# A change to a kernel

A Trainium2 kernel in raw Bass. Each change is traced through the code before it is run; then its result is given, and at the end why.

## The inputs

From the reference program:

~~~python
kernel_name = 'mk_decoder_postln_d1_seqx_r8_68d850'
~~~

The reference program's inputs, by name, type and shape:

~~~text
x: float32 [64, 64, 128]
ctx_768: float32 [64, 64, 96]
L0_attn_g1: float32 [128]
L0_attn_Wq: float32 [1024, 128]
L0_attn_Wkv: float32 [128, 128]
L0_attn_Wout: float32 [128, 1024]
L0_attn_g2: float32 [128]
L0_xattn_Wq: float32 [128, 1024]
L0_xattn_Wk: float32 [96, 1024]
L0_xattn_Wv: float32 [96, 1024]
L0_xattn_Wo: float32 [1024, 128]
L0_xattn_bo: float32 [128]
L0_ffn_Wr: float32 [8, 128]
L0_ffn_br: float32 [8]
L0_ffn_Wl1: float32 [8, 128, 512]
L0_ffn_bl1: float32 [8, 512]
L0_ffn_Wl2: float32 [8, 256, 128]
L0_ffn_bl2: float32 [8, 128]
L0_ffn_biases_N: float32 [8]
~~~

## The kernel

This version passes the check below. Parts that the changes do not touch are left out, as marked.

~~~python
from contextlib import ExitStack
import concourse.bass as bass
from concourse import mybir
F32 = mybir.dt.float32
F32R = mybir.dt.float32r
BF16 = mybir.dt.bfloat16
ALU = mybir.AluOpType
ACT = mybir.ActivationFunctionType
AX = mybir.AxisListType
P = 128
D = 128
SEQ = 64
PB = P // SEQ
HEADS = 16
DH = 64
NBLK = HEADS * DH // P
HBLK = NBLK // 2
EPS = 1e-5
FUTURE = -32768.0
def later(t, n):
    return t >= n if isinstance(t, int) else True
def decoder(nc, x, ctxT, g1, wqT, wkvT, woutT, g2, xwq, xwk, xwv, xwo, bo, wrT, br, wl1, bl1, wl2, bl2, bN, out):
    TOK = x.shape[0]
    T = TOK // P
    CD = ctxT.shape[0]
    NE = wrT.shape[1]
    HID = wl2.shape[2] * P
    NH = HID // P
    GT = 4
    G = T // GT
    GN = GT * P
    W = NBLK * P
    HW = W // 2
    ctx = ExitStack()
    with ctx:
        def sb(name, shape, dt=F32):
            return ctx.enter_context(nc.sbuf_tensor(name, shape, dt))
        def sem(name):
            return ctx.enter_context(nc.semaphore(name))
        bank = [ctx.enter_context(nc.psum_tensor(f"bank{i}", [P, 512], F32)) for i in range(8)]
        ident = sb("ident", [P, P])
# ... lines 42 to 56 left out
        wout_sb = sb("wout_sb", [P, NBLK, D])
        xwq_sb = sb("xwq_sb", [P, W])
        xwk_sb = sb("xwk_sb", [CD, W])
        xwv_hi, xwv_lo = sb("xwv_hi", [CD, W], F32R), sb("xwv_lo", [CD, W], F32R)
        xwo_sb = sb("xwo_sb", [P, NBLK, D])
        wr_sb = sb("wr_sb", [P, NE])
        wl1_hi, wl1_lo = sb("wl1_hi", [P, NE, 2 * HID], F32R), sb("wl1_lo", [P, NE, 2 * HID], F32R)
        wl2_sb = sb("wl2_sb", [P, NE, NH, D])
        bl1_sb = sb("bl1_sb", [P, NE, 2 * NH])
        bl2_sb = sb("bl2_sb", [NE, D])
        X = sb("X", [P, T, D])
# ... lines 68 to 72 left out
        xs = sb("xs", [P, 2, D])
# ... lines 74 to 76 left out
        xT = sb("xT", [P, 2, P])
        xT_hi, xT_lo = sb("xT_hi", [P, 2, P], F32R), sb("xT_lo", [P, 2, P], F32R)
        wide = sb("wide", [P, W + DH])
# ... lines 80 to 84 left out
        QT = sb("QT", [P, 2, NBLK, P])
        KBD = sb("KBD", [P, 2, PB, NBLK, P])
        VBD = sb("VBD", [P, 2, PB, NBLK, P])
        PR = sb("PR", [P, 2, W])
        PT = sb("PT", [P, W])
        OT = sb("OT", [P, NBLK, P])
        L = sb("L", [P, HEADS])
        rL = sb("rL", [P, 2, HEADS])
# ... lines 93 to 104 left out
        cT_hi, cT_lo = sb("cT_hi", [CD, 2, P], F32R), sb("cT_lo", [CD, 2, P], F32R)
# ... lines 106 to 110 left out
        fT = sb("fT", [P, 2, GN])
        fT_hi, fT_lo = sb("fT_hi", [P, 2, GN], F32R), sb("fT_lo", [P, 2, GN], F32R)
        sg = sb("sg", [P, 2, GN])
        gT = sb("gT", [P, 2, NH, GN])
        sc = sb("sc", [P, GT, NE])
        scb = sb("scb", [P, GT, NE])
        top = sb("top", [P, GT, 8])
# ... lines 118 to 128 left out
        fmv = sb("fmv", [P, GT, 2])
        fve = sb("fve", [P, GT])
        frs = sb("frs", [P, GT])
        yo = sb("yo", [P, 2, GT, D])
        block = ctx.enter_context(nc.Block())
        x_first, x_rest = sem("x_first"), sem("x_rest")
        w_self, w_cross, w_ffn = sem("w_self"), sem("w_cross"), sem("w_ffn")
        staged, split, consts = sem("staged"), sem("split"), sem("consts")
        zeroed = sem("zeroed")
        slices = []
        for c in range(2):
            slices.append((wqT[:, c * HW:(c + 1) * HW], P, wq_hi[:, c * HW:(c + 1) * HW], wq_lo[:, c * HW:(c + 1) * HW]))
        for c in range(2):
            slices.append((xwv[:, c * HW:(c + 1) * HW], CD, xwv_hi[:, c * HW:(c + 1) * HW],
                           xwv_lo[:, c * HW:(c + 1) * HW]))
        for n in range(NE):
            slices.append((wl1[:, n, :], P, wl1_hi[:, n, :], wl1_lo[:, n, :]))
        SELF_SPLITS, CROSS_SPLITS, ALL_SPLITS = 2, 4, len(slices)
        a = {n: sem("a_" + n) for n in (
            "stats", "aggr", "var", "rstd", "xn", "xT_ps", "xT", "xhi", "xlo", "kv", "q", "sq", "vS", "v", "ssq", "pow",
            "cap", "qn", "kn", "knT", "kbd", "qT_ps", "qT", "s", "exp", "sum", "rl", "norm", "pT_ps", "pT",
            "o", "oT", "y", "yS", "y1", "y2", "y3", "yrstd", "yn", "yr", "z1", "z2", "z3", "zrstd", "x1")}
        b = {n: sem("b_" + n) for n in (
            "ctx", "chi", "clo", "xs", "xT_ps", "xT", "q", "qT", "k", "kbd", "v", "vbd0", "vbd1", "s", "max", "sub", "exp",
            "zero", "sum", "rl", "pT_ps", "pT", "pv", "on", "oT_ps", "oT", "y", "r", "rb", "z1", "z2", "z3", "zrstd", "x2")}
        f = {n: sem("f_" + n) for n in (
            "xs", "xT_ps", "xT", "xhi", "xlo", "sc_ps", "sc", "scb", "top", "topi", "topf", "sel1", "sel", "smax",
            "sh", "ex", "exs", "es", "er", "ew", "ewT_ps", "ewT", "bias", "init", "w1", "silu", "g", "w2", "acc",
            "st", "mv", "ve", "rstd", "yo", "out")}
        def pipeline(eng, body, first, last):
            for i in range(first):
                body(i, i % 2)
            with eng.Fori(first // 2, T // 2 - 1) as j:
                body(2 * j, 0)
                body(2 * j + 1, 1)
            for i in range(T - 2, last + 1):
                body(i, i % 2)
        A_FIRST, B_FIRST = 6, 4
# ... lines 167 to 174 left out
        def dve_wait(sem_, value):
            nc.vector.wait_ge(sem_, value)
            nc.vector.tensor_copy(seen[:, 1:2], seen[:, 0:1])
        def pool_copy(dst, src):
            one = ones[:, :]
            if len(src.shape) == 3:
                one = one.unsqueeze(2)
            return nc.gpsimd.tensor_tensor(dst, src, one.broadcast_to(list(src.shape)), ALU.mult)
        def b_vbd(copy, eng, t, p, c):
            eng.wait_ge(b["v"], 2 * t + c + 1)
            if later(t, 2):
                eng.wait_ge(b["pv"], 2 * (t - 2) + c + 1)
            for s in range(PB):
                for h in range(2):
                    v = copy(VBD[h * DH:(h + 1) * DH, p, s, c * HBLK:(c + 1) * HBLK, h * DH:(h + 1) * DH],
                             bank[2 + c][s * SEQ:(s + 1) * SEQ, :].rearrange("k (a h d) -> k a h d", a=HBLK, h=2)
                             [:, :, h, :])
            v.then_inc(b["vbd1" if c else "vbd0"], 1)
        def stage_of(fn, i, p, back):
            t = i - back
            if isinstance(t, int) and not 0 <= t < T:
                return
            fn(t, (p - back) % 2)
# ... lines 198 to 214 left out
        def _(pool):
# ... lines 216 to 229 left out
            for h in range(PB):
                pool.wait_ge(consts, 8 + h)
                c = causal[h * SEQ:(h + 1) * SEQ, :, :]
                nc.gpsimd.affine_select(out=c, in_=c, compare_op=ALU.is_ge, fill=FUTURE, base=0,
                                        pattern=[[0, HEADS // 2], [-1, SEQ]], channel_multiplier=1)\
                  .then_inc(consts, 1)
            pool.wait_ge(consts, 8 + PB)
            nc.gpsimd.affine_select(out=ident_b[:, :], in_=ident_b[:, :], compare_op=ALU.is_equal, fill=0.0, base=0,
                                    pattern=[[-1, P]], channel_multiplier=1).then_inc(consts, 1)
            nc.gpsimd.dma_start(xwq_sb[:, :], xwq).then_inc(w_cross, 16)
            nc.gpsimd.dma_start(xwk_sb[:, :], xwk).then_inc(w_cross, 16)
            nc.gpsimd.dma_start(xwo_sb[:, :, :], xwo).then_inc(w_cross, 16)
            nc.gpsimd.dma_start(bo_sb[:, :], bo.partition_broadcast(P)).then_inc(w_cross, 16)
            nc.gpsimd.dma_start(wr_sb[:, :], wrT).then_inc(w_ffn, 16)
            nc.gpsimd.dma_start(br_sb[:, :], br.partition_broadcast(P)).then_inc(w_ffn, 16)
            nc.gpsimd.dma_start(bN_sb[:, :], bN.partition_broadcast(P)).then_inc(w_ffn, 16)
            nc.gpsimd.dma_start(wl2_sb[:, :, :, :], wl2).then_inc(w_ffn, 16)
            nc.gpsimd.dma_start(bl1_sb[:, :, :], bl1).then_inc(w_ffn, 16)
            nc.gpsimd.dma_start(bl2_sb[:, :], bl2).then_inc(w_ffn, 16)
            pool.wait_ge(consts, 11)
            def ln_in(t, p):
                pool.wait_ge(a["var"], t + 1)
                nc.gpsimd.tensor_tensor(rs[:, p, :], ve[:, p, :], mhalf[:, 0:1], ALU.pow).then_inc(a["rstd"], 1)
# ... lines 253 to 267 left out
                nc.gpsimd.tensor_tensor(rs3[:, :], ve3[:, :], mhalf[:, 0:1], ALU.pow).then_inc(a["zrstd"], 1)
            def body(i, p):
                if isinstance(i, int) and i == 0:
                    ln_in(0, 0)
                stage_of(ln_in, i, p, -1)
                stage_of(y_rstd, i, p, 4)
                stage_of(norms, i, p, 0)
                stage_of(z_rstd, i, p, 4)
                stage_of(weights, i, p, 1)
            pipeline(pool, body, A_FIRST, T + 3)
            def fetch(t, p):
                pool.wait_ge(a["x1"], t + 1)
                if later(t, 2):
                    pool.wait_ge(b["xT_ps"], t - 1)
                pool_copy(xs[:, p, :], X[:, bass.ds(t, 1), :].rearrange("q a d -> q (a d)"))\
                  .then_inc(b["xs"], 1)
            def cross_tail(t, p):
                pool.wait_ge(b["z3"], t + 1)
                nc.gpsimd.tensor_tensor(rs3[:, :], ve3[:, :], mhalf[:, 0:1], ALU.pow).then_inc(b["zrstd"], 1)
            def cross(i, p):
                if isinstance(i, int) and i == 0:
                    fetch(0, 0)
                stage_of(fetch, i, p, -1)
                stage_of(cross_tail, i, p, 3)
            pipeline(pool, cross, B_FIRST, T + 2)
            def group_front(g, p):
                pool.wait_ge(b["x2"], GT * (g + 1))
                if later(g, 1):
                    pool.wait_ge(f["xT_ps"], g)
                pool_copy(xg[:, :, :], X[:, bass.ds(g * GT, GT), :]).then_inc(f["xs"], 1)
                pool.wait_ge(f["sh"], g + 1)
                nc.gpsimd.tensor_tensor(ex[:, :, :].rearrange("p a b -> p (a b)"), euler[:, 0:GT * NE],
                                        sh[:, :, :].rearrange("p a b -> p (a b)"), ALU.pow).then_inc(f["ex"], 1)
# ... lines 301 to 312 left out
        def _(act):
            def x_T(t, p):
                act.wait_ge(a["xT_ps"], t + 1)
                if later(t, 2):
                    act.wait_ge(a["q"], 2 * (t - 1))
                    act.wait_ge(a["xlo"], t - 1)
                nc.scalar.activation(xT[:, p, :], bank[0][:, 0:P], ACT.Copy, scale=g1_sb[:, 0:1]).then_inc(a["xT"], 1)
                act.wait_ge(a["xT"], t + 1)
                nc.scalar.activation(xT_hi[:, p, :], xT[:, p, :], ACT.Copy).then_inc(a["xhi"], 1)
# ... lines 322 to 391 left out
            def bx_T(t, p):
                act.wait_ge(b["xT_ps"], t + 1)
                if later(t, 2):
                    act.wait_ge(b["q"], 2 * (t - 1))
                nc.scalar.activation(xT[:, p, :], bank[0][:, 0:P], ACT.Copy).then_inc(b["xT"], 1)
            def c_hi(t, p):
                act.wait_ge(b["ctx"], 16 * (t + 1))
                if later(t, 2):
                    act.wait_ge(b["v"], 2 * (t - 1))
                nc.scalar.activation(cT_hi[:, p, :], cT[:, p, :], ACT.Copy).then_inc(b["chi"], 1)
            def load_ctx(t, p):
                if later(t, 1):
                    act.wait_ge(b["ctx"], 16 * t)
                if later(t, 2):
                    act.wait_ge(b["k"], 2 * (t - 1))
                    act.wait_ge(b["chi"], t - 1)
                    act.wait_ge(b["clo"], t - 1)
                act.dma_start(cT[:, p, :], ctxT[:, bass.ds(t * P, P)]).then_inc(b["ctx"], 16)
            def b_q(t, p, c):
                if later(t, 2):
                    act.wait_ge(b["s"], 2 * (t - 1))
                act.wait_ge(b["q"], 2 * t + c + 1)
                nc.scalar.activation(QT[:, p, c * HBLK:(c + 1) * HBLK, :].rearrange("d a q -> d (a q)"),
                                     bank[2 + c][:, :], ACT.Copy).then_inc(b["qT"], 1)
            def b_k(t, p, c):
                act.wait_ge(b["k"], 2 * t + c + 1)
                for h in range(2):
                    r = slice(h * DH, (h + 1) * DH)
                    k = nc.scalar.activation(KBD[r, p, :, c * HBLK:(c + 1) * HBLK, r],
                                             bank[2 + c][r, :].rearrange("d (a s k) -> d s a k", a=HBLK, s=PB),
                                             ACT.Copy)
                k.then_inc(b["kbd"], 1)
            def b_exp(t, p, c):
                act.wait_ge(b["sub"], 2 * t + c + 1)
                v = PR[:, p, c * HW:(c + 1) * HW]
                nc.scalar.activation(v, v, ACT.Exp, scale=DH ** -0.5).then_inc(b["exp"], 1)
            def b_oT(t, p):
                if later(t, 1):
                    act.wait_ge(b["y"], t)
                for c in range(2):
                    act.wait_ge(b["oT_ps"], 2 * t + c + 1)
                    nc.scalar.activation(OT[:, c * HBLK:(c + 1) * HBLK, :].rearrange("d a q -> d (a q)"),
                                         bank[4 + c][:, :], ACT.Copy).then_inc(b["oT"], 1)
            def b_pT(t, p):
                if later(t, 1):
                    act.wait_ge(b["pv"], 2 * t)
                for c in range(2):
                    act.wait_ge(b["pT_ps"], 2 * t + c + 1)
                    nc.scalar.activation(PT[:, c * HW:(c + 1) * HW], bank[4 + c][:, :], ACT.Copy)\
                      .then_inc(b["pT"], 1)
            def cross(i, p):
                if isinstance(i, int) and i == 0:
                    load_ctx(1, 1)
                    c_hi(0, 0)
                    bx_T(0, 0)
                stage_of(lambda t, q: b_q(t, q, 0), i, p, 0)
                stage_of(b_oT, i, p, 3)
                stage_of(lambda t, q: b_exp(t, q, 0), i, p, 1)
                stage_of(lambda t, q: b_q(t, q, 1), i, p, 0)
                stage_of(lambda t, q: b_k(t, q, 0), i, p, 0)
                stage_of(lambda t, q: b_exp(t, q, 1), i, p, 1)
                stage_of(b_pT, i, p, 2)
                stage_of(lambda t, q: b_k(t, q, 1), i, p, 0)
                stage_of(bx_T, i, p, -1)
                stage_of(c_hi, i, p, -1)
                stage_of(load_ctx, i, p, -2)
                stage_of(lambda t, q: b_vbd(nc.scalar.copy, act, t, q, 1), i, p, 0)
            pipeline(act, cross, B_FIRST, T + 2)
            act.wait_ge(w_ffn, 96)
            def front_x(g, p):
                act.wait_ge(f["xT_ps"], g + 1)
                if later(g, 2):
                    act.wait_ge(f["sc_ps"], g - 1)
                    act.wait_ge(f["xlo"], g - 1)
                nc.scalar.activation(fT[:, p, :], bank[6][:, :], ACT.Copy).then_inc(f["xT"], 1)
                act.wait_ge(f["xT"], g + 1)
                if later(g, 2):
                    act.wait_ge(f["w1"], 2 * NH * NE * (g - 1))
                nc.scalar.activation(fT_hi[:, p, :], fT[:, p, :], ACT.Copy).then_inc(f["xhi"], 1)
# ... lines 471 to 505 left out
        def _(dve):
            V = nc.vector
# ... lines 508 to 510 left out
            def split_slice(n):
                _, rows, hi, lo = slices[n]
                dve.wait_ge(staged, 16 * (n + 1))
                V.tensor_copy(hi, stage[0:rows, :]).then_inc(split, 1)
                dve.wait_ge(split, 2 * n + 1)
                V.tensor_tensor(lo, stage[0:rows, :], hi.bitcast(F32), ALU.subtract).then_inc(split, 1)
            def ln_a(t, p):
                V.bn_stats(st[:, :], X[:, bass.ds(t, 1), :].rearrange("q a d -> q (a d)")).then_inc(a["stats"], 1)
                dve_wait(a["stats"], t + 1)
                V.bn_aggr(mv[:, p, :], st[:, :]).then_inc(a["aggr"], 1)
                dve.wait_ge(a["aggr"], t + 1)
                V.tensor_scalar(ve[:, p, :], mv[:, p, 1:2], EPS, None, ALU.add).then_inc(a["var"], 1)
# ... lines 523 to 569 left out
                V.tensor_reduce(L[:, :], v, AX.X, ALU.add).then_inc(a["sum"], 1)
# ... lines 571 to 594 left out
                V.tensor_scalar(ve3[:, :], mv3[:, 1:2], EPS, None, ALU.add).then_inc(a["z3"], 1)
# ... lines 596 to 604 left out
            def body(i, p):
# ... lines 606 to 618 left out
                stage_of(x_lo, i, p, -1)
                stage_of(softmax, i, p, 1)
                stage_of(tail_c, i, p, 4)
                if isinstance(i, int) and i < 5:
                    for n in range(SELF_SPLITS + 2 * i, SELF_SPLITS + 2 * i + 2):
                        split_slice(n)
            pipeline(dve, body, A_FIRST, T + 3)
            V.memset(KBD[:, :, :, 1:NBLK, :], 0.0)
            V.memset(VBD[:, :, :, 1:NBLK, :], 0.0).then_inc(b["zero"], 1)
            def c_lo(t, p):
                dve.wait_ge(b["chi"], t + 1)
                if later(t, 2):
                    dve.wait_ge(b["v"], 2 * (t - 1))
                V.tensor_tensor(cT_lo[:, p, :], cT[:, p, :], cT_hi[:, p, :].bitcast(F32), ALU.subtract)\
                 .then_inc(b["clo"], 1)
            def b_max(t, p, c):
                dve.wait_ge(b["s"], 2 * t + c + 1)
                v = bank[6][:, :].rearrange("q (h k) -> q h k", k=SEQ)
                V.tensor_reduce(mx[:, 0:HEADS // 2], v, AX.X, ALU.max).then_inc(b["max"], 1)
                dve.wait_ge(b["max"], 2 * t + c + 1)
                if later(t, 2):
                    dve.wait_ge(b["pT_ps"], 2 * (t - 1))
                V.tensor_tensor(PR[:, p, c * HW:(c + 1) * HW].rearrange("q (h k) -> q h k", k=SEQ), v,
                                mx[:, 0:HEADS // 2].unsqueeze(2).broadcast_to([P, HEADS // 2, SEQ]), ALU.subtract)\
                 .then_inc(b["sub"], 1)
            def b_sum(t, p):
                dve.wait_ge(b["exp"], 2 * (t + 1))
                V.tensor_reduce(L[:, :], PR[:, p, :].rearrange("q (h k) -> q h k", k=SEQ), AX.X, ALU.add)\
                 .then_inc(b["sum"], 1)
                dve.wait_ge(b["sum"], t + 1)
                V.reciprocal(rL[:, p, :], L[:, :]).then_inc(b["rl"], 1)
            def b_on(t, p, c):
                dve.wait_ge(b["pv"], 2 * t + c + 1)
                dve.wait_ge(b["rl"], t + 1)
                if later(t, 1):
                    dve.wait_ge(b["oT_ps"], 2 * t)
                hs = slice(c * HEADS // 2, (c + 1) * HEADS // 2)
                V.tensor_tensor(wide[:, c * HW:(c + 1) * HW].rearrange("q (h d) -> q h d", d=DH),
                                bank[7][:, :].rearrange("q (h d) -> q h d", d=DH),
                                rL[:, p, hs].unsqueeze(2).broadcast_to([P, HEADS // 2, DH]), ALU.mult)\
                 .then_inc(b["on"], 1)
            def b_tail_a(t, p):
                dve.wait_ge(b["y"], t + 1)
                V.tensor_tensor(r1[:, :], bank[1][:, 0:D], X[:, bass.ds(t, 1), :].rearrange("q a d -> q (a d)"),
                                ALU.add).then_inc(b["r"], 1)
                dve.wait_ge(b["r"], t + 1)
                V.tensor_tensor(r2[:, :], r1[:, :], bo_sb[:, :], ALU.add).then_inc(b["rb"], 1)
                dve.wait_ge(b["rb"], t + 1)
                V.bn_stats(st3[:, :], r2[:, :]).then_inc(b["z1"], 1)
                dve_wait(b["z1"], t + 1)
                V.bn_aggr(mv3[:, :], st3[:, :]).then_inc(b["z2"], 1)
                dve.wait_ge(b["z2"], t + 1)
                V.tensor_scalar(ve3[:, :], mv3[:, 1:2], EPS, None, ALU.add).then_inc(b["z3"], 1)
            def b_tail_b(t, p):
                dve.wait_ge(b["zrstd"], t + 1)
                V.tensor_scalar(X[:, bass.ds(t, 1), :].rearrange("q a d -> q (a d)"), r2[:, :], mv3[:, 0:1],
                                rs3[:, :], ALU.subtract, ALU.mult).then_inc(b["x2"], 1)
            dve.wait_ge(w_cross, 64)
            def cross(i, p):
                if isinstance(i, int) and i == 0:
                    c_lo(0, 0)
                stage_of(lambda t, q: b_max(t, q, 0), i, p, 1)
                stage_of(lambda t, q: b_max(t, q, 1), i, p, 1)
                stage_of(b_sum, i, p, 1)
                stage_of(b_tail_a, i, p, 3)
                stage_of(lambda t, q: b_on(t, q, 0), i, p, 2)
                stage_of(lambda t, q: b_vbd(V.tensor_copy, dve, t, q, 0), i, p, 0)
                stage_of(lambda t, q: b_on(t, q, 1), i, p, 2)
                stage_of(b_tail_b, i, p, 3)
                stage_of(c_lo, i, p, -1)
            pipeline(dve, cross, B_FIRST, T + 2)
            dve.wait_ge(w_ffn, 96)
            def front(g, p):
                dve.wait_ge(f["xhi"], g + 1)
                if later(g, 2):
                    dve.wait_ge(f["w1"], 2 * NH * NE * (g - 1))
                V.tensor_tensor(fT_lo[:, p, :], fT[:, p, :], fT_hi[:, p, :].bitcast(F32), ALU.subtract)\
                 .then_inc(f["xlo"], 1)
# ... lines 697 to 811 left out
        def _(pe):
            M = nc.tensor.matmul
            def three(out_, l_hi, l_lo, r_hi, r_lo):
                M(out_, l_hi, r_lo, start=True, stop=False)
                M(out_, l_lo, r_hi, start=False, stop=False)
                return M(out_, l_hi, r_hi, start=False, stop=True)
            def x_T(t, p):
                pe.wait_ge(a["xn"], t + 1)
                if later(t, 4):
                    pe.wait_ge(a["yS"], t - 3)
                elif t:
                    pe.wait_ge(a["xT"], t)
                nc.tensor.transpose(bank[0][:, 0:P], xn[:, p, :], ident[:, :]).then_inc(a["xT_ps"], 1)
# ... lines 825 to 876 left out
            def values(t, p, s):
                pe.wait_ge(a["pT"], 2 * (t + 1))
                pe.wait_ge(a["v"], t + 1)
                if s and isinstance(t, int) and t >= T - 3:
                    pe.wait_ge(a["xT"], T)
                    pe.wait_ge(a["yS"], t)
                elif s:
                    pe.wait_ge(a["xT"], t + 4)
                elif isinstance(t, int) and t == T - 1:
                    pe.wait_ge(a["oT"], 2 * t)
                else:
                    pe.wait_ge(a["kbd"], t + 2)
                M(bank[0 if s else 7][:, :], VBD[:, p, s, 0, :], PT[:, s * HW:(s + 1) * HW], start=True, stop=True)\
                    .then_inc(a["o"], 1)
# ... lines 891 to 895 left out
            pe.wait_ge(consts, 11)
            pe.wait_ge(w_self, 64)
            pe.wait_ge(split, 2 * SELF_SPLITS)
            pe.wait_ge(zeroed, 1)
            def body(i, p):
                if isinstance(i, int) and i == 0:
                    x_T(0, 0)
                stage_of(qkv, i, p, 0)
                stage_of(qk_T, i, p, 1)
                stage_of(project, i, p, 3)
                stage_of(lambda t, q: scores(t, q, 0), i, p, 1)
                stage_of(lambda t, q: p_T(t, q, 0), i, p, 2)
                stage_of(lambda t, q: p_T(t, q, 1), i, p, 2)
                stage_of(x_T, i, p, -1)
                stage_of(lambda t, q: scores(t, q, 1), i, p, 1)
                stage_of(lambda t, q: values(t, q, 0), i, p, 2)
                stage_of(lambda t, q: values(t, q, 1), i, p, 2)
            pipeline(pe, body, A_FIRST, T + 3)
            pe.wait_ge(a["x1"], T)
            pe.wait_ge(w_cross, 64)
            pe.wait_ge(split, 2 * CROSS_SPLITS)
            pe.wait_ge(b["zero"], 1)
            def bx_T(t, p):
                pe.wait_ge(b["xs"], t + 1)
                if later(t, 1):
                    pe.wait_ge(b["xT"], t)
                nc.tensor.transpose(bank[0][:, 0:P], xs[:, p, :], ident[:, :]).then_inc(b["xT_ps"], 1)
            def b_q(t, p, c):
                pe.wait_ge(b["xT"], t + 1)
                if later(t, 1):
                    pe.wait_ge(b["vbd1" if c else "vbd0"], t)
                for k in range(HBLK):
                    blk = c * HBLK + k
                    m = M(bank[2 + c][:, k * P:(k + 1) * P], xwq_sb[:, blk * P:(blk + 1) * P], xT[:, p, :],
                          start=True, stop=True)
                m.then_inc(b["q"], 1)
            def b_k(t, p, c):
                pe.wait_ge(b["ctx"], 16 * (t + 1))
                pe.wait_ge(b["qT"], 2 * t + c + 1)
                for k in range(HBLK):
                    blk = c * HBLK + k
                    m = M(bank[2 + c][:, k * P:(k + 1) * P], xwk_sb[:, blk * P:(blk + 1) * P], cT[:, p, :],
                          start=True, stop=True)
                m.then_inc(b["k"], 1)
            def b_v(t, p, c):
                pe.wait_ge(b["clo"], t + 1)
                pe.wait_ge(b["kbd"], 2 * t + c + 1)
                s = slice(c * HW, (c + 1) * HW)
                three(bank[2 + c][:, :], cT_hi[:, p, :], cT_lo[:, p, :], xwv_hi[:, s], xwv_lo[:, s])\
                    .then_inc(b["v"], 1)
            def b_s(t, p, c):
                pe.wait_ge(b["qT"], 2 * t + c + 1)
                pe.wait_ge(b["kbd"], 2 * t + c + 1)
                if later(t, 1) or c:
                    pe.wait_ge(b["sub"], 2 * t + c)
                for k in range(HBLK):
                    for s in range(PB):
                        m = M(bank[6][s * SEQ:(s + 1) * SEQ, k * P:(k + 1) * P],
                              QT[:, p, c * HBLK + k, s * SEQ:(s + 1) * SEQ], KBD[:, p, s, c * HBLK + k, :],
                              start=True, stop=True)
                m.then_inc(b["s"], 1)
            def b_oT(t, p):
                pe.wait_ge(b["on"], 2 * (t + 1))
                for c in range(2):
                    pe.wait_ge(b["pT"], 2 * t + c + 1)
                    for k in range(HBLK):
                        blk = c * HBLK + k
                        m = nc.tensor.transpose(bank[4 + c][:, k * P:(k + 1) * P], wide[:, blk * P:(blk + 1) * P],
                                                ident[:, :])
                    m.then_inc(b["oT_ps"], 1)
            def b_pT(t, p):
                pe.wait_ge(b["exp"], 2 * (t + 1))
                for c in range(2):
                    if later(t, 1):
                        pe.wait_ge(b["oT"], 2 * (t - 1) + c + 1)
                    for k in range(HBLK):
                        blk = c * HBLK + k
                        m = nc.tensor.transpose(bank[4 + c][:, k * P:(k + 1) * P], PR[:, p, blk * P:(blk + 1) * P],
                                                ident[:, :])
                    m.then_inc(b["pT_ps"], 1)
            def b_y(t, p):
                pe.wait_ge(b["oT"], 2 * (t + 1))
                if later(t, 1):
                    pe.wait_ge(b["r"], t)
                for k in range(NBLK):
                    m = M(bank[1][:, 0:D], OT[:, k, :], xwo_sb[:, k, :], start=(k == 0), stop=(k == NBLK - 1))
                m.then_inc(b["y"], 1)
            def b_pv(t, p, c):
                pe.wait_ge(b["pT"], 2 * t + c + 1)
                pe.wait_ge(b["vbd1" if c else "vbd0"], t + 1)
                if later(t, 1) or c:
                    pe.wait_ge(b["on"], 2 * t + c)
                for k in range(HBLK):
                    for s in range(PB):
                        blk = c * HBLK + k
                        m = M(bank[7][s * SEQ:(s + 1) * SEQ, k * P:(k + 1) * P],
                              PT[:, blk * P + s * SEQ:blk * P + (s + 1) * SEQ], VBD[:, p, s, blk, :],
                              start=True, stop=True)
                m.then_inc(b["pv"], 1)
            def cross(i, p):
                if isinstance(i, int) and i == 0:
                    bx_T(0, 0)
                stage_of(lambda t, q: b_s(t, q, 0), i, p, 1)
                stage_of(lambda t, q: b_q(t, q, 0), i, p, 0)
                stage_of(b_oT, i, p, 3)
                stage_of(lambda t, q: b_q(t, q, 1), i, p, 0)
                stage_of(lambda t, q: b_s(t, q, 1), i, p, 1)
                stage_of(lambda t, q: b_k(t, q, 0), i, p, 0)
                stage_of(b_y, i, p, 3)
                stage_of(b_pT, i, p, 2)
                stage_of(lambda t, q: b_k(t, q, 1), i, p, 0)
                stage_of(bx_T, i, p, -1)
                stage_of(lambda t, q: b_pv(t, q, 0), i, p, 2)
                stage_of(lambda t, q: b_v(t, q, 0), i, p, 0)
                stage_of(lambda t, q: b_pv(t, q, 1), i, p, 2)
                stage_of(lambda t, q: b_v(t, q, 1), i, p, 0)
            pipeline(pe, cross, B_FIRST, T + 2)
            pe.wait_ge(b["x2"], T)
            pe.wait_ge(w_ffn, 96)
            pe.wait_ge(split, 2 * ALL_SPLITS)
            def front_x(g, p):
                pe.wait_ge(f["xs"], g + 1)
                if later(g, 1):
                    pe.wait_ge(f["ewT"], g)
                for tt in range(GT):
                    m = nc.tensor.transpose(bank[6][:, tt * P:(tt + 1) * P], xg[:, tt, :], ident[:, :])
                m.then_inc(f["xT_ps"], 1)
# ... lines 1023 to 1085 left out
def kernel(x, ctx_768, L0_attn_g1, L0_attn_Wq, L0_attn_Wkv, L0_attn_Wout, L0_attn_g2, L0_xattn_Wq, L0_xattn_Wk,
# ... lines 1087 to 1091 left out
    def lay(v, shape=None, order=None):
        v = np.asarray(v)
        if shape is not None:
            v = v.reshape(shape)
        if order is not None:
            v = v.transpose(order)
        return np.ascontiguousarray(v)
    B, S, width = x.shape
    NE, _, H2 = L0_ffn_Wl1.shape
    arrays = {
# ... lines 1102 to 1107 left out
        "g2": lay(L0_attn_g2),
        "xwq": lay(L0_xattn_Wq),
        "xwk": lay(L0_xattn_Wk),
        "xwv": lay(L0_xattn_Wv),
        "xwo": lay(L0_xattn_Wo, (NBLK, P, width), (1, 0, 2)),
        "bo": lay(L0_xattn_bo),
        "wrT": lay(L0_ffn_Wr, None, (1, 0)),
# ... lines 1115 to 1122 left out
    args = [nc.dram_tensor(f"in_{n}", v.shape, F32, kind="ExternalInput").ap() for n, v in arrays.items()]
    out = nc.dram_tensor("out", (B * S, width), F32, kind="ExternalOutput").ap()
# ... lines 1125 to 1128 left out
~~~

## The check

Each version is built for the chip and then run in the instruction-level simulator with its race detector on. The run must end, and the outputs must be finite and agree with the reference within bounds. A version can fail by a data race, a semaphore race, a deadlock, NaN or inf, wrong values, a read of memory that it has not written, or a refusal by the build. The simulator fills memory that was never written with NaN and refuses most reads of bytes that still belong to an earlier tile.

## Change 1, to the kernel above

~~~diff
--- before.py
+++ after.py
@@ -19,7 +19,7 @@
 FUTURE = -32768.0
 def later(t, n):
     return t >= n if isinstance(t, int) else True
-def decoder(nc, x, ctxT, g1, wqT, wkvT, woutT, g2, xwq, xwk, xwv, xwo, bo, wrT, br, wl1, bl1, wl2, bl2, bN, out):
+def decoder(nc, x, ctxT, g1, wqT, wkvT, woutT, g2, xwq, xwk, xwvT, xwo, bo, wrT, br, wl1, bl1, wl2, bl2, bN, out):
     TOK = x.shape[0]
     T = TOK // P
     CD = ctxT.shape[0]
@@ -31,6 +31,8 @@
     GN = GT * P
     W = NBLK * P
     HW = W // 2
+    NVO = HEADS * D // HW
+    HVO = HEADS // NVO
     ctx = ExitStack()
     with ctx:
         def sb(name, shape, dt=F32):
@@ -57,8 +59,11 @@
         wout_sb = sb("wout_sb", [P, NBLK, D])
         xwq_sb = sb("xwq_sb", [P, W])
         xwk_sb = sb("xwk_sb", [CD, W])
-        xwv_hi, xwv_lo = sb("xwv_hi", [CD, W], F32R), sb("xwv_lo", [CD, W], F32R)
-        xwo_sb = sb("xwo_sb", [P, NBLK, D])
+        room = sb("room", [P, 2 * NH * GN])
+        xwvT_sb = room[:, 0:NBLK * CD].rearrange("p (a c) -> p a c", a=NBLK)
+        xwo_sb = room[:, NH * GN:NH * GN + NBLK * D].rearrange("p (a d) -> p a d", a=NBLK)
+        gT = room[:, :].rearrange("p (b a t) -> p b a t", b=2, a=NH)
+        vo_hi, vo_lo = sb("vo_hi", [CD, NVO, HW], F32R), sb("vo_lo", [CD, NVO, HW], F32R)
         wr_sb = sb("wr_sb", [P, NE])
         wl1_hi, wl1_lo = sb("wl1_hi", [P, NE, 2 * HID], F32R), sb("wl1_lo", [P, NE, 2 * HID], F32R)
         wl2_sb = sb("wl2_sb", [P, NE, NH, D])
@@ -111,7 +116,6 @@
         fT = sb("fT", [P, 2, GN])
         fT_hi, fT_lo = sb("fT_hi", [P, 2, GN], F32R), sb("fT_lo", [P, 2, GN], F32R)
         sg = sb("sg", [P, 2, GN])
-        gT = sb("gT", [P, 2, NH, GN])
         sc = sb("sc", [P, GT, NE])
         scb = sb("scb", [P, GT, NE])
         top = sb("top", [P, GT, 8])
@@ -129,28 +133,25 @@
         fmv = sb("fmv", [P, GT, 2])
         fve = sb("fve", [P, GT])
         frs = sb("frs", [P, GT])
-        yo = sb("yo", [P, 2, GT, D])
+        yo = wide[:, 0:2 * GT * D].rearrange("p (b a d) -> p b a d", b=2, a=GT)
         block = ctx.enter_context(nc.Block())
         x_first, x_rest = sem("x_first"), sem("x_rest")
-        w_self, w_cross, w_ffn = sem("w_self"), sem("w_cross"), sem("w_ffn")
+        w_self, w_vo, w_cross, w_ffn = sem("w_self"), sem("w_vo"), sem("w_cross"), sem("w_ffn")
         staged, split, consts = sem("staged"), sem("split"), sem("consts")
         zeroed = sem("zeroed")
         slices = []
         for c in range(2):
             slices.append((wqT[:, c * HW:(c + 1) * HW], P, wq_hi[:, c * HW:(c + 1) * HW], wq_lo[:, c * HW:(c + 1) * HW]))
-        for c in range(2):
-            slices.append((xwv[:, c * HW:(c + 1) * HW], CD, xwv_hi[:, c * HW:(c + 1) * HW],
-                           xwv_lo[:, c * HW:(c + 1) * HW]))
         for n in range(NE):
             slices.append((wl1[:, n, :], P, wl1_hi[:, n, :], wl1_lo[:, n, :]))
-        SELF_SPLITS, CROSS_SPLITS, ALL_SPLITS = 2, 4, len(slices)
+        SELF_SPLITS, ALL_SPLITS = 2, len(slices)
         a = {n: sem("a_" + n) for n in (
             "stats", "aggr", "var", "rstd", "xn", "xT_ps", "xT", "xhi", "xlo", "kv", "q", "sq", "vS", "v", "ssq", "pow",
             "cap", "qn", "kn", "knT", "kbd", "qT_ps", "qT", "s", "exp", "sum", "rl", "norm", "pT_ps", "pT",
             "o", "oT", "y", "yS", "y1", "y2", "y3", "yrstd", "yn", "yr", "z1", "z2", "z3", "zrstd", "x1")}
         b = {n: sem("b_" + n) for n in (
-            "ctx", "chi", "clo", "xs", "xT_ps", "xT", "q", "qT", "k", "kbd", "v", "vbd0", "vbd1", "s", "max", "sub", "exp",
-            "zero", "sum", "rl", "pT_ps", "pT", "pv", "on", "oT_ps", "oT", "y", "r", "rb", "z1", "z2", "z3", "zrstd", "x2")}
+            "ctx", "chi", "clo", "xs", "xT_ps", "xT", "q", "qT", "k", "kbd", "u", "u_act", "u_dve", "vo", "vo_hi", "vo_lo", "norm", "s", "max", "sub", "exp",
+            "zero", "sum", "rl", "pT_ps", "pT", "y", "r", "rb", "z1", "z2", "z3", "zrstd", "x2")}
         f = {n: sem("f_" + n) for n in (
             "xs", "xT_ps", "xT", "xhi", "xlo", "sc_ps", "sc", "scb", "top", "topi", "topf", "sel1", "sel", "smax",
             "sh", "ex", "exs", "es", "er", "ew", "ewT_ps", "ewT", "bias", "init", "w1", "silu", "g", "w2", "acc",
@@ -180,16 +181,18 @@
             if len(src.shape) == 3:
                 one = one.unsqueeze(2)
             return nc.gpsimd.tensor_tensor(dst, src, one.broadcast_to(list(src.shape)), ALU.mult)
-        def b_vbd(copy, eng, t, p, c):
-            eng.wait_ge(b["v"], 2 * t + c + 1)
+        U_BANK = (7, 2, 3, 4)
+        def b_u(copy, eng, t, p, c):
+            eng.wait_ge(b["u"], NVO * t + c + 1)
             if later(t, 2):
-                eng.wait_ge(b["pv"], 2 * (t - 2) + c + 1)
+                eng.wait_ge(b["y"], t - 1)
+            blocks = HVO // 2
             for s in range(PB):
                 for h in range(2):
-                    v = copy(VBD[h * DH:(h + 1) * DH, p, s, c * HBLK:(c + 1) * HBLK, h * DH:(h + 1) * DH],
-                             bank[2 + c][s * SEQ:(s + 1) * SEQ, :].rearrange("k (a h d) -> k a h d", a=HBLK, h=2)
-                             [:, :, h, :])
-            v.then_inc(b["vbd1" if c else "vbd0"], 1)
+                    u = copy(VBD[h * SEQ:(h + 1) * SEQ, p, s, c * blocks:(c + 1) * blocks, :],
+                             bank[U_BANK[c]][s * SEQ:(s + 1) * SEQ, :]
+                             .rearrange("k (a h d) -> k a h d", a=blocks, h=2)[:, :, h, :])
+            u.then_inc(b["u_dve" if c % 2 else "u_act"], 1)
         def stage_of(fn, i, p, back):
             t = i - back
             if isinstance(t, int) and not 0 <= t < T:
@@ -236,9 +239,10 @@
             pool.wait_ge(consts, 8 + PB)
             nc.gpsimd.affine_select(out=ident_b[:, :], in_=ident_b[:, :], compare_op=ALU.is_equal, fill=0.0, base=0,
                                     pattern=[[-1, P]], channel_multiplier=1).then_inc(consts, 1)
+            nc.gpsimd.dma_start(xwvT_sb[:, :, :], xwvT).then_inc(w_vo, 16)
+            nc.gpsimd.dma_start(xwo_sb[:, :, :], xwo).then_inc(w_vo, 16)
             nc.gpsimd.dma_start(xwq_sb[:, :], xwq).then_inc(w_cross, 16)
             nc.gpsimd.dma_start(xwk_sb[:, :], xwk).then_inc(w_cross, 16)
-            nc.gpsimd.dma_start(xwo_sb[:, :, :], xwo).then_inc(w_cross, 16)
             nc.gpsimd.dma_start(bo_sb[:, :], bo.partition_broadcast(P)).then_inc(w_cross, 16)
             nc.gpsimd.dma_start(wr_sb[:, :], wrT).then_inc(w_ffn, 16)
             nc.gpsimd.dma_start(br_sb[:, :], br.partition_broadcast(P)).then_inc(w_ffn, 16)
@@ -281,6 +285,11 @@
                     pool.wait_ge(b["xT_ps"], t - 1)
                 pool_copy(xs[:, p, :], X[:, bass.ds(t, 1), :].rearrange("q a d -> q (a d)"))\
                   .then_inc(b["xs"], 1)
+            def b_weights(t, p):
+                pool.wait_ge(b["rl"], t + 1)
+                v = PR[:, p, :].rearrange("q (h k) -> q h k", k=SEQ)
+                nc.gpsimd.tensor_tensor(v, v, rL[:, p, :].unsqueeze(2).broadcast_to([P, HEADS, SEQ]), ALU.mult)\
+                  .then_inc(b["norm"], 1)
             def cross_tail(t, p):
                 pool.wait_ge(b["z3"], t + 1)
                 nc.gpsimd.tensor_tensor(rs3[:, :], ve3[:, :], mhalf[:, 0:1], ALU.pow).then_inc(b["zrstd"], 1)
@@ -289,6 +298,7 @@
                     fetch(0, 0)
                 stage_of(fetch, i, p, -1)
                 stage_of(cross_tail, i, p, 3)
+                stage_of(b_weights, i, p, 1)
             pipeline(pool, cross, B_FIRST, T + 2)
             def group_front(g, p):
                 pool.wait_ge(b["x2"], GT * (g + 1))
@@ -397,7 +407,7 @@
             def c_hi(t, p):
                 act.wait_ge(b["ctx"], 16 * (t + 1))
                 if later(t, 2):
-                    act.wait_ge(b["v"], 2 * (t - 1))
+                    act.wait_ge(b["u"], NVO * (t - 1))
                 nc.scalar.activation(cT_hi[:, p, :], cT[:, p, :], ACT.Copy).then_inc(b["chi"], 1)
             def load_ctx(t, p):
                 if later(t, 1):
@@ -425,16 +435,9 @@
                 act.wait_ge(b["sub"], 2 * t + c + 1)
                 v = PR[:, p, c * HW:(c + 1) * HW]
                 nc.scalar.activation(v, v, ACT.Exp, scale=DH ** -0.5).then_inc(b["exp"], 1)
-            def b_oT(t, p):
+            def b_pT(t, p):
                 if later(t, 1):
                     act.wait_ge(b["y"], t)
-                for c in range(2):
-                    act.wait_ge(b["oT_ps"], 2 * t + c + 1)
-                    nc.scalar.activation(OT[:, c * HBLK:(c + 1) * HBLK, :].rearrange("d a q -> d (a q)"),
-                                         bank[4 + c][:, :], ACT.Copy).then_inc(b["oT"], 1)
-            def b_pT(t, p):
-                if later(t, 1):
-                    act.wait_ge(b["pv"], 2 * t)
                 for c in range(2):
                     act.wait_ge(b["pT_ps"], 2 * t + c + 1)
                     nc.scalar.activation(PT[:, c * HW:(c + 1) * HW], bank[4 + c][:, :], ACT.Copy)\
@@ -445,17 +448,17 @@
                     c_hi(0, 0)
                     bx_T(0, 0)
                 stage_of(lambda t, q: b_q(t, q, 0), i, p, 0)
-                stage_of(b_oT, i, p, 3)
                 stage_of(lambda t, q: b_exp(t, q, 0), i, p, 1)
                 stage_of(lambda t, q: b_q(t, q, 1), i, p, 0)
+                stage_of(b_pT, i, p, 2)
+                stage_of(lambda t, q: b_exp(t, q, 1), i, p, 1)
                 stage_of(lambda t, q: b_k(t, q, 0), i, p, 0)
-                stage_of(lambda t, q: b_exp(t, q, 1), i, p, 1)
-                stage_of(b_pT, i, p, 2)
                 stage_of(lambda t, q: b_k(t, q, 1), i, p, 0)
                 stage_of(bx_T, i, p, -1)
                 stage_of(c_hi, i, p, -1)
                 stage_of(load_ctx, i, p, -2)
-                stage_of(lambda t, q: b_vbd(nc.scalar.copy, act, t, q, 1), i, p, 0)
+                stage_of(lambda t, q: b_u(nc.scalar.copy, act, t, q, 0), i, p, 0)
+                stage_of(lambda t, q: b_u(nc.scalar.copy, act, t, q, 2), i, p, 0)
             pipeline(act, cross, B_FIRST, T + 2)
             act.wait_ge(w_ffn, 96)
             def front_x(g, p):
@@ -514,6 +517,12 @@
                 V.tensor_copy(hi, stage[0:rows, :]).then_inc(split, 1)
                 dve.wait_ge(split, 2 * n + 1)
                 V.tensor_tensor(lo, stage[0:rows, :], hi.bitcast(F32), ALU.subtract).then_inc(split, 1)
+            def vo_split(c):
+                dve.wait_ge(b["vo"], c + 1)
+                V.tensor_copy(vo_hi[:, c, :], bank[4 + c][0:CD, :]).then_inc(b["vo_hi"], 1)
+                dve.wait_ge(b["vo_hi"], c + 1)
+                V.tensor_tensor(vo_lo[:, c, :], bank[4 + c][0:CD, :], vo_hi[:, c, :].bitcast(F32), ALU.subtract)\
+                 .then_inc(b["vo_lo"], 1)
             def ln_a(t, p):
                 V.bn_stats(st[:, :], X[:, bass.ds(t, 1), :].rearrange("q a d -> q (a d)")).then_inc(a["stats"], 1)
                 dve_wait(a["stats"], t + 1)
@@ -619,16 +628,18 @@
                 stage_of(x_lo, i, p, -1)
                 stage_of(softmax, i, p, 1)
                 stage_of(tail_c, i, p, 4)
-                if isinstance(i, int) and i < 5:
-                    for n in range(SELF_SPLITS + 2 * i, SELF_SPLITS + 2 * i + 2):
+                if isinstance(i, int) and i == 0:
+                    for c in range(NVO):
+                        vo_split(c)
+                    V.memset(KBD[:, :, :, 1:NBLK, :], 0.0).then_inc(b["zero"], 1)
+                elif isinstance(i, int) and i < 5:
+                    for n in range(2 * i, 2 * i + 2):
                         split_slice(n)
             pipeline(dve, body, A_FIRST, T + 3)
-            V.memset(KBD[:, :, :, 1:NBLK, :], 0.0)
-            V.memset(VBD[:, :, :, 1:NBLK, :], 0.0).then_inc(b["zero"], 1)
             def c_lo(t, p):
                 dve.wait_ge(b["chi"], t + 1)
                 if later(t, 2):
-                    dve.wait_ge(b["v"], 2 * (t - 1))
+                    dve.wait_ge(b["u"], NVO * (t - 1))
                 V.tensor_tensor(cT_lo[:, p, :], cT[:, p, :], cT_hi[:, p, :].bitcast(F32), ALU.subtract)\
                  .then_inc(b["clo"], 1)
             def b_max(t, p, c):
@@ -647,16 +658,6 @@
                  .then_inc(b["sum"], 1)
                 dve.wait_ge(b["sum"], t + 1)
                 V.reciprocal(rL[:, p, :], L[:, :]).then_inc(b["rl"], 1)
-            def b_on(t, p, c):
-                dve.wait_ge(b["pv"], 2 * t + c + 1)
-                dve.wait_ge(b["rl"], t + 1)
-                if later(t, 1):
-                    dve.wait_ge(b["oT_ps"], 2 * t)
-                hs = slice(c * HEADS // 2, (c + 1) * HEADS // 2)
-                V.tensor_tensor(wide[:, c * HW:(c + 1) * HW].rearrange("q (h d) -> q h d", d=DH),
-                                bank[7][:, :].rearrange("q (h d) -> q h d", d=DH),
-                                rL[:, p, hs].unsqueeze(2).broadcast_to([P, HEADS // 2, DH]), ALU.mult)\
-                 .then_inc(b["on"], 1)
             def b_tail_a(t, p):
                 dve.wait_ge(b["y"], t + 1)
                 V.tensor_tensor(r1[:, :], bank[1][:, 0:D], X[:, bass.ds(t, 1), :].rearrange("q a d -> q (a d)"),
@@ -673,19 +674,18 @@
                 dve.wait_ge(b["zrstd"], t + 1)
                 V.tensor_scalar(X[:, bass.ds(t, 1), :].rearrange("q a d -> q (a d)"), r2[:, :], mv3[:, 0:1],
                                 rs3[:, :], ALU.subtract, ALU.mult).then_inc(b["x2"], 1)
-            dve.wait_ge(w_cross, 64)
+            dve.wait_ge(w_cross, 48)
             def cross(i, p):
                 if isinstance(i, int) and i == 0:
                     c_lo(0, 0)
                 stage_of(lambda t, q: b_max(t, q, 0), i, p, 1)
+                stage_of(b_tail_a, i, p, 3)
                 stage_of(lambda t, q: b_max(t, q, 1), i, p, 1)
+                stage_of(b_tail_b, i, p, 3)
                 stage_of(b_sum, i, p, 1)
-                stage_of(b_tail_a, i, p, 3)
-                stage_of(lambda t, q: b_on(t, q, 0), i, p, 2)
-                stage_of(lambda t, q: b_vbd(V.tensor_copy, dve, t, q, 0), i, p, 0)
-                stage_of(lambda t, q: b_on(t, q, 1), i, p, 2)
-                stage_of(b_tail_b, i, p, 3)
                 stage_of(c_lo, i, p, -1)
+                stage_of(lambda t, q: b_u(V.tensor_copy, dve, t, q, 1), i, p, 0)
+                stage_of(lambda t, q: b_u(V.tensor_copy, dve, t, q, 3), i, p, 0)
             pipeline(dve, cross, B_FIRST, T + 2)
             dve.wait_ge(w_ffn, 96)
             def front(g, p):
@@ -897,9 +897,20 @@
             pe.wait_ge(w_self, 64)
             pe.wait_ge(split, 2 * SELF_SPLITS)
             pe.wait_ge(zeroed, 1)
+            def vo_product():
+                pe.wait_ge(w_vo, 32)
+                for c in range(NVO):
+                    for k in range(HVO):
+                        h = HVO * c + k
+                        r = slice(h % 2 * DH, (h % 2 + 1) * DH)
+                        m = M(bank[4 + c][0:CD, k * D:(k + 1) * D], xwvT_sb[r, h // 2, :], xwo_sb[r, h // 2, :],
+                              start=True, stop=True)
+                    m.then_inc(b["vo"], 1)
             def body(i, p):
                 if isinstance(i, int) and i == 0:
                     x_T(0, 0)
+                if isinstance(i, int) and i == 1:
+                    pe.wait_ge(b["vo_lo"], NVO)
                 stage_of(qkv, i, p, 0)
                 stage_of(qk_T, i, p, 1)
                 stage_of(project, i, p, 3)
@@ -910,10 +921,11 @@
                 stage_of(lambda t, q: scores(t, q, 1), i, p, 1)
                 stage_of(lambda t, q: values(t, q, 0), i, p, 2)
                 stage_of(lambda t, q: values(t, q, 1), i, p, 2)
+                if isinstance(i, int) and i == 0:
+                    vo_product()
             pipeline(pe, body, A_FIRST, T + 3)
             pe.wait_ge(a["x1"], T)
-            pe.wait_ge(w_cross, 64)
-            pe.wait_ge(split, 2 * CROSS_SPLITS)
+            pe.wait_ge(w_cross, 48)
             pe.wait_ge(b["zero"], 1)
             def bx_T(t, p):
                 pe.wait_ge(b["xs"], t + 1)
@@ -923,7 +935,7 @@
             def b_q(t, p, c):
                 pe.wait_ge(b["xT"], t + 1)
                 if later(t, 1):
-                    pe.wait_ge(b["vbd1" if c else "vbd0"], t)
+                    pe.wait_ge(b["u_act"] if c else b["u_dve"], 2 * t if c else 2 * t - 1)
                 for k in range(HBLK):
                     blk = c * HBLK + k
                     m = M(bank[2 + c][:, k * P:(k + 1) * P], xwq_sb[:, blk * P:(blk + 1) * P], xT[:, p, :],
@@ -937,12 +949,19 @@
                     m = M(bank[2 + c][:, k * P:(k + 1) * P], xwk_sb[:, blk * P:(blk + 1) * P], cT[:, p, :],
                           start=True, stop=True)
                 m.then_inc(b["k"], 1)
-            def b_v(t, p, c):
+            def b_uv(t, p, c):
                 pe.wait_ge(b["clo"], t + 1)
-                pe.wait_ge(b["kbd"], 2 * t + c + 1)
-                s = slice(c * HW, (c + 1) * HW)
-                three(bank[2 + c][:, :], cT_hi[:, p, :], cT_lo[:, p, :], xwv_hi[:, s], xwv_lo[:, s])\
-                    .then_inc(b["v"], 1)
+                if c in (1, 2):
+                    pe.wait_ge(b["kbd"], 2 * t + c)
+                elif c == 3:
+                    if later(t, 2):
+                        pe.wait_ge(b["pT"], 2 * (t - 1))
+                    elif t:
+                        pe.wait_ge(b["u_dve"], 2 * t)
+                elif later(t, 1):
+                    pe.wait_ge(b["u_act"], 2 * t - 1)
+                three(bank[U_BANK[c]][:, :], cT_hi[:, p, :], cT_lo[:, p, :], vo_hi[:, c, :], vo_lo[:, c, :])\
+                    .then_inc(b["u"], 1)
             def b_s(t, p, c):
                 pe.wait_ge(b["qT"], 2 * t + c + 1)
                 pe.wait_ge(b["kbd"], 2 * t + c + 1)
@@ -954,61 +973,45 @@
                               QT[:, p, c * HBLK + k, s * SEQ:(s + 1) * SEQ], KBD[:, p, s, c * HBLK + k, :],
                               start=True, stop=True)
                 m.then_inc(b["s"], 1)
-            def b_oT(t, p):
-                pe.wait_ge(b["on"], 2 * (t + 1))
+            def b_pT(t, p):
+                pe.wait_ge(b["norm"], t + 1)
                 for c in range(2):
-                    pe.wait_ge(b["pT"], 2 * t + c + 1)
-                    for k in range(HBLK):
-                        blk = c * HBLK + k
-                        m = nc.tensor.transpose(bank[4 + c][:, k * P:(k + 1) * P], wide[:, blk * P:(blk + 1) * P],
-                                                ident[:, :])
-                    m.then_inc(b["oT_ps"], 1)
-            def b_pT(t, p):
-                pe.wait_ge(b["exp"], 2 * (t + 1))
-                for c in range(2):
-                    if later(t, 1):
-                        pe.wait_ge(b["oT"], 2 * (t - 1) + c + 1)
+                    if c and later(t, 1):
+                        pe.wait_ge(b["pT"], 2 * t)
+                    elif isinstance(t, int) and t == T - 1:
+                        pe.wait_ge(b["pT"], 2 * t)
+                    elif not c:
+                        pe.wait_ge(b["u_dve"], 2 * (t + 2))
                     for k in range(HBLK):
                         blk = c * HBLK + k
                         m = nc.tensor.transpose(bank[4 + c][:, k * P:(k + 1) * P], PR[:, p, blk * P:(blk + 1) * P],
                                                 ident[:, :])
                     m.then_inc(b["pT_ps"], 1)
             def b_y(t, p):
-                pe.wait_ge(b["oT"], 2 * (t + 1))
+                pe.wait_ge(b["pT"], 2 * (t + 1))
+                pe.wait_ge(b["u_act"], 2 * (t + 1))
+                pe.wait_ge(b["u_dve"], 2 * (t + 1))
                 if later(t, 1):
                     pe.wait_ge(b["r"], t)
-                for k in range(NBLK):
-                    m = M(bank[1][:, 0:D], OT[:, k, :], xwo_sb[:, k, :], start=(k == 0), stop=(k == NBLK - 1))
+                for s in range(PB):
+                    for k in range(NBLK):
+                        m = M(bank[1][s * SEQ:(s + 1) * SEQ, 0:D], PT[:, k * P + s * SEQ:k * P + (s + 1) * SEQ],
+                              VBD[:, p, s, k, :], start=(k == 0), stop=(k == NBLK - 1))
                 m.then_inc(b["y"], 1)
-            def b_pv(t, p, c):
-                pe.wait_ge(b["pT"], 2 * t + c + 1)
-                pe.wait_ge(b["vbd1" if c else "vbd0"], t + 1)
-                if later(t, 1) or c:
-                    pe.wait_ge(b["on"], 2 * t + c)
-                for k in range(HBLK):
-                    for s in range(PB):
-                        blk = c * HBLK + k
-                        m = M(bank[7][s * SEQ:(s + 1) * SEQ, k * P:(k + 1) * P],
-                              PT[:, blk * P + s * SEQ:blk * P + (s + 1) * SEQ], VBD[:, p, s, blk, :],
-                              start=True, stop=True)
-                m.then_inc(b["pv"], 1)
             def cross(i, p):
                 if isinstance(i, int) and i == 0:
                     bx_T(0, 0)
                 stage_of(lambda t, q: b_s(t, q, 0), i, p, 1)
                 stage_of(lambda t, q: b_q(t, q, 0), i, p, 0)
-                stage_of(b_oT, i, p, 3)
                 stage_of(lambda t, q: b_q(t, q, 1), i, p, 0)
+                stage_of(b_pT, i, p, 2)
                 stage_of(lambda t, q: b_s(t, q, 1), i, p, 1)
                 stage_of(lambda t, q: b_k(t, q, 0), i, p, 0)
-                stage_of(b_y, i, p, 3)
-                stage_of(b_pT, i, p, 2)
                 stage_of(lambda t, q: b_k(t, q, 1), i, p, 0)
+                stage_of(b_y, i, p, 2)
                 stage_of(bx_T, i, p, -1)
-                stage_of(lambda t, q: b_pv(t, q, 0), i, p, 2)
-                stage_of(lambda t, q: b_v(t, q, 0), i, p, 0)
-                stage_of(lambda t, q: b_pv(t, q, 1), i, p, 2)
-                stage_of(lambda t, q: b_v(t, q, 1), i, p, 0)
+                for c in range(NVO):
+                    stage_of(lambda t, q: b_uv(t, q, c), i, p, 0)
             pipeline(pe, cross, B_FIRST, T + 2)
             pe.wait_ge(b["x2"], T)
             pe.wait_ge(w_ffn, 96)
@@ -1108,7 +1111,7 @@
         "g2": lay(L0_attn_g2),
         "xwq": lay(L0_xattn_Wq),
         "xwk": lay(L0_xattn_Wk),
-        "xwv": lay(L0_xattn_Wv),
+        "xwvT": lay(L0_xattn_Wv, (-1, NBLK, P), (2, 1, 0)),
         "xwo": lay(L0_xattn_Wo, (NBLK, P, width), (1, 0, 2)),
         "bo": lay(L0_xattn_bo),
         "wrT": lay(L0_ffn_Wr, None, (1, 0)),
~~~

### Trace

1. The diff in order.
- Signature: `xwv` becomes `xwvT`; `NVO`, `HVO` are new.
- Buffers: `xwv_hi/lo`, `xwo_sb`, `gT` go; `room` holds `xwvT_sb`, `xwo_sb` and `gT`; `vo_hi/lo` are new; `yo` becomes a view of `wide`.
- Semaphores: `w_vo`, `u`, `u_act`, `u_dve`, `vo`, `vo_hi`, `vo_lo`, `norm` come; `v`, `vbd*`, `pv`, `on`, `oT*` go. `slices` loses two entries.
- `b_u` replaces `b_vbd`, with `U_BANK = (7, 2, 3, 4)`.
- Pool: two DMAs on `w_vo`, `w_cross` falls to 48, and `b_weights` is new.
- ACT: `b_oT` goes, `b_u` 0 and 2 come, and the stage order changes.
- DVE: `vo_split` and the KBD memset go into i=0; the VBD memset and `b_on` go; `b_u` 1 and 3 come.
- PE: `vo_product`, `b_uv`, new `b_pT` and `b_y`; `b_oT` and `b_pv` go.
- Host: `xwvT` layout.

2. Sizes. W=1024 and HW=512, so NVO=16*128/512=4 and HVO=4. The same `stage` serves HW-wide and 2*HID-wide slices, consistent with HID=256, NH=2. `room` is 2*2*512=2048 floats. `xwvT_sb` takes 8*CD, at most 1024; `xwo_sb` takes 1024..2048, so they are disjoint. `yo` takes 1024 of `wide`'s 1088. Per partition, 8 + 4 + 8 + 4 KiB go and 8 + 16 KiB come: no growth.

3. Split counts. The old loop took n=2..11 of the 12 slices with NE=8. The new one runs i=1..4 with `range(2 * i, 2 * i + 2)`, giving n=2..9, and `len(slices)`=10. `ALL_SPLITS` can be met. The stage-loading DMAs are left out.

4. Product algebra. `xwvT` is Wv as (CD, 8, 128) transposed to (128, 8, CD). Head h sits at block h//2, rows h%2*64. `M` contracts 64 rows of Wv_h with Wo_h into `bank[4 + c][0:CD, k*128...]`. So U[key, h, :] = ctx Wv_h Wo_h. `b_u` puts head parity h at rows h*64 and sequence s in VBD's s axis, blocks 2c, 2c+1. `b_y` contracts PT rows (parity, key) of block k with VBD[:, p, s, k, :] for queries of s, summing eight blocks. This equals softmax times V times Wo. All eight blocks are written in full, so no VBD zero is needed and self-attention's block 0 is overwritten.

5. Does alternating `r` rows 0:64 and 64:128 into one bank collide? The Trainium skill on PSUM says different row tiles may not write one bank at once, and that such writes raised an error when measured. `vo_product` alternates row tiles within `bank[4 + c]`, with only queue order between them. On silicon this is a real hazard. The columns written are disjoint and every matmul has `start=True`, so no bytes overlap and no sum depends on cleared bits. Whether the simulator's detector treats two instructions of the one PE queue as concurrent is not shown. This stays an open risk.

6. vo handover. PE waits `w_vo` 32 (two DMAs, full total). DVE waits `vo` c+1, copies to `vo_hi`, waits `vo_hi`, then subtracts with one PSUM input. PE at i=1 waits `vo_lo` 4 before reusing banks 4..7. Does DVE at i=0 need PE's i=1? Printed `x_lo(1)` follows `x_T(1)`, issued in PE's i=0. The `qkv` banks and DVE's other i=0 stages are left out, so nothing is claimed for those.

7. KBD memset at i=0 touches blocks 1..7. Self-attention's KBD stages are left out; the printed `values` uses VBD block 0. ACT's cross KBD writes follow `b["k"]`, which PE issues after `b["zero"]`. Closed for cross.

8. Banks in cross.
- Bank 2: `b_q(t,0)` waits `u_dve` 2t-1, which is u1(t-1). `b_k` waits `qT`; uv1 waits `kbd` 2t+1.
- Bank 3: `b_q(t,1)` waits `u_act` 2t, which is u2(t-1); uv2 waits `kbd` 2t+2.
- Bank 7: uv0 waits `u_act` 2t-1, which is u0(t-1).
- Bank 4: uv3(0) follows the vo reads and x1. uv3(1) waits `u_dve` 2. uv3(5) waits `pT` 8, so pT(3) has been drained. `b_pT(3)` c=0 waits `u_dve` 10, which is u3(4). At T-1 no u3(T) exists, and the branch waits `pT` 2(T-1) instead.
- Bank 5: c=1 waits `pT` 2t.
- Bank 1: `b_y` waits `r` t.

9. Removed waits. VBD reuse: `b_u` waits `y` t-1, so y(t-2) is done. PT reuse: ACT waits `y` t. cT_hi and cT_lo reuse: `u` 4(t-1). PR: exp, sum, `rl`, Pool's in-place multiply, `norm`, then PE transpose; `b_max` waits `pT_ps` 2(t-1) before rewriting that half. rL[p] rewriting comes after that same wait, which implies the Pool read finished. All these closures are printed.

10. Deadlock, a middle trip i=6. PE: s0(5), q0(6), q1(6), pT(4), s1(5), k0, k1, y(4), xT(7), uv(6). `b_pT(4)` needs `norm` 5, from Pool's trip 5 after DVE's sum(4), and u3(5), also DVE trip 5. ACT: q0(6), exp0(5), q1(6), pT(4), exp1(5), k0. exp0(5) needs DVE max0(5), which needs s0(5) and `pT_ps` 8, from PE trip 5. DVE tail_a(3) needs y(3), from PE trip 5. s1(5) needs sub0(5). max1(5) then follows, and tail_b(3) needs Pool cross_tail(3), whose predecessor fetch(7) needs xT_ps(5), done. y(4) needs `r` of tile 3, given earlier in DVE trip 6. c_lo(7) needs chi(7): ACT reaches it after kbd and xT(7). No cycle.

11. First and last trips. At i=0, ACT's `load_ctx(1)` precedes `c_hi(0)`, so only the unprinted tile-0 load is needed. At i=T+1, PE runs pT(T-1) and y(T-1); at T+2 only the tails run. The loop variable `c` is used in lambdas called at once, so late binding does no harm.

12. Aliases. `gT` overwrites `room` in the FFN, long after PE's vo matmuls, which `vo` and later PE semaphores cover. `yo` reuses `wide`, which cross no longer touches. `w_cross` is 3*16=48 and both printed waits say 48.

13. Weighing. Counts, banks and the cross order close. The riskiest new access is uv3 in bank 4, closed by `pT` 2(t-1) together with `u_dve` 2(t+2). Remaining doubts are the row tiles of step 5 (a bank conflict) and the unprinted self-attention banks at i=0. The forecast is a pass, with B as the leading alternative.

Verdict before the run: it passes the check (chance of passing: 70 in 100).

### Result

The version failed with a data race.

~~~text
PsumBankConflict: PSUM bank conflict (core 0): PE WRITE(bank4) and the earlier PE WRITE(bank4) both use PSUM bank 4, partitions 0-31, and nothing orders them: the earlier instruction is PE instruction #10 and engine PE is only synchronized with PE instructions through #8. PSUM collision: two Tensor Engine matmuls from different row tiles (stationary operands at SBUF partitions 0 and 64, tiling mode 64x128) write the same PSUM bank quadrant (partitions 0-95 and 0-95) without ordering. The PE array runs different row tiles of one tiling mode concurrently; on trn2 this is NRT error 1004 (PSUM_COLLISION) at 4 or more fp32 columns per matmul and silently wrong sums at 1-2 columns.
Prior Instruction I-4260 :  PE Matmult wait:S[w_vo]>=32 out=[dt.float32@bank4_set:[[512, 96], [1, 128]]] in=[dt.float32@room_set+1024:[[2048, 64], [1, 128]], dt.float32@room_set:[[2048, 64], [1, 96]]] start_tensor_calc=True stop_tensor_calc=True tile_size=(64, 128) tile_position=(0, 0) 
Current Instruction I-4261 :  PE Matmult out=[dt.float32@bank4_set+128:[[512, 96], [1, 128]]] in=[dt.float32@room_set+132096:[[2048, 64], [1, 128]], dt.float32@room_set+131072:[[2048, 64], [1, 96]]] start_tensor_calc=True stop_tensor_calc=True tile_size=(64, 128) tile_position=(64, 0) 
~~~

## Trying a fix

Step 5 of the trace found this: `r` alternates between rows 0 and 64. I-4260 (heads `k=0`) and I-4261 (`k=1`) write bank4 from those row tiles with no wait between. A completion wait has to separate even and odd heads in every bank.

~~~diff
--- before.py
+++ after.py
@@ -519,5 +519,5 @@
                 V.tensor_tensor(lo, stage[0:rows, :], hi.bitcast(F32), ALU.subtract).then_inc(split, 1)
             def vo_split(c):
-                dve.wait_ge(b["vo"], c + 1)
+                dve.wait_ge(b["vo"], NVO + c + 1)
                 V.tensor_copy(vo_hi[:, c, :], bank[4 + c][0:CD, :]).then_inc(b["vo_hi"], 1)
                 dve.wait_ge(b["vo_hi"], c + 1)
@@ -900,11 +900,14 @@
             def vo_product():
                 pe.wait_ge(w_vo, 32)
-                for c in range(NVO):
-                    for k in range(HVO):
-                        h = HVO * c + k
-                        r = slice(h % 2 * DH, (h % 2 + 1) * DH)
-                        m = M(bank[4 + c][0:CD, k * D:(k + 1) * D], xwvT_sb[r, h // 2, :], xwo_sb[r, h // 2, :],
-                              start=True, stop=True)
-                    m.then_inc(b["vo"], 1)
+                for odd in range(2):
+                    if odd:
+                        pe.wait_ge(b["vo"], NVO)
+                    for c in range(NVO):
+                        for k in range(odd, HVO, 2):
+                            h = HVO * c + k
+                            r = slice(odd * DH, (odd + 1) * DH)
+                            m = M(bank[4 + c][0:CD, k * D:(k + 1) * D], xwvT_sb[r, h // 2, :], xwo_sb[r, h // 2, :],
+                                  start=True, stop=True)
+                        m.then_inc(b["vo"], 1)
             def body(i, p):
                 if isinstance(i, int) and i == 0:
~~~

All even heads use rows 0:64 and raise `vo` to 4; the PE waits for that before any odd head writes from rows 64:128. The odd heads raise `vo` to 8, and DVE waits 5 to 8, once per finished bank. The new wait needs only earlier PE work, so it adds no cycle. Buffers and columns stay the same. The remaining risk is a second fault in banks 5 to 7 or in the cross stages that this one hid. Chance of passing: 82 in 100.

The patched version passed the check.

The pass confirms that one completion wait between the head parities clears the conflict in all four banks, and that the raised DVE counts 5 to 8 fit. It does not confirm behaviour on silicon, as the patched version was not run on a chip. The patch cures the fault. It gives up overlap: DVE cannot split bank 4 until the even products of all four banks are done. No other printed place needs the same mending.

## Why change 1 failed

The deciding rule is on the Trainium skill's PSUM page and in the message: matmuls from different row tiles of one tiling mode may not write one bank and quadrant at the same time, and software must order them. Before the change, the printed matmuls took their operands from partition 0 upward, so no two row tiles met in a bank. A chip would be harmed: each matmul writes 128 fp32 columns, and error 1004 is reported from 4 columns upward.

The trace in hindsight. Step 5 found the exact pair and the rule, then let it go. It said that there is "only queue order between them", noted that "no bytes overlap and no sum depends on cleared bits", and left the rest as "an open risk" because the detector's view of one PE queue "is not shown". It also called the pair a real hazard on silicon, which holds. The reasons about bytes and accumulation bits answer a different question, since the rule is stated by bank and quadrant, and the doubt about the detector does not lessen the hazard. With no wait inside the k loop, the rule already decided the case. Step 13 still listed the row tiles among its remaining doubts, but it named `uv3` as the riskiest new access and forecast a pass. The patched version changes nothing at `uv3`, and it passes.

Step 2's growth figure is right: `gT` (8 KiB), `xwo_sb` (4), `yo` (4) and `xwv_hi/lo` (8) go, 24 KiB in all, against 24 KiB for `room` and `vo_hi/lo`. The conclusion of no growth holds.

To carry over. When a change adds matmuls that contract 64 rows or fewer, compare the start partitions of the operands of all matmuls of one tiling mode that write one PSUM bank quadrant: if they differ, a completion wait or an explicit drain must stand between them, even on the one PE queue and with disjoint columns.
